# A change to a kernel

A Trainium2 kernel in raw Bass. Each change is traced through the code before it is run; then its result is given, and at the end why.

## The inputs

From the reference program:

~~~python
kernel_name = 'mk_decoder_postln_d2_seqx_r8_3a38f2'
~~~

The reference program's inputs, by name, type and shape:

~~~text
x: float32 [16, 64, 512]
ctx_4096: float32 [16, 64, 512]
mask_1x1xSxS2_ff0: float32 [1, 1, 64, 64]
L0_attn_wq: float32 [4096, 512]
L0_attn_wk: float32 [1024, 512]
L0_attn_wv: float32 [1024, 512]
L0_attn_wo: float32 [512, 4096]
L0_xattn_Wq: float32 [512, 64]
L0_xattn_Wkv: float32 [1024, 64]
L0_xattn_Wout: float32 [64, 512]
L0_xattn_b_out: float32 [64]
L0_xattn_g: float32 [1, 64, 1]
L0_ffn_gate_q: int32 [1792, 512]
L0_ffn_gate_s: float32 [1792, 4]
L0_ffn_up_q: int32 [1792, 512]
L0_ffn_up_s: float32 [1792, 4]
L0_ffn_down_q: int32 [512, 1792]
L0_ffn_down_s: float32 [512, 14]
L1_attn_w_qkv: float32 [512, 6144]
L1_attn_w_o: float32 [4096, 512]
L1_xattn_q_proj_w: float32 [4096, 512]
L1_xattn_k_proj_w: float32 [1024, 512]
L1_xattn_v_proj_w: float32 [1024, 512]
L1_xattn_o_proj_w: float32 [512, 4096]
L1_xattn_q_norm_w: float32 [128]
L1_xattn_k_norm_w: float32 [128]
L1_ffn_W_base: float32 [512, 512]
L1_ffn_b_base: float32 [512]
L1_ffn_W_gate: float32 [8, 512]
L1_ffn_W_thr: float32 [512]
L1_ffn_b_thr: float32 [1]
L1_ffn_A_w: float32 [8, 16, 512]
L1_ffn_B_w: float32 [8, 512, 16]
~~~

## The kernel

This version passes the check below. Parts that the changes do not touch are left out, as marked.

~~~python
from contextlib import ExitStack
import concourse.bass as bass
from concourse import mybir
F32 = mybir.dt.float32
F32R = mybir.dt.float32r
I32 = mybir.dt.int32
ALU = mybir.AluOpType
ACT = mybir.ActivationFunctionType
AX_X = mybir.AxisListType.X
P = 128
B, S, DM = 16, 64, 512
TOK = B * S
NT = TOK // P
KT = DM // P
NKV, G, HD = 8, 4, 128
# ... lines 16 to 22 left out
E_, R_ = 8, 16
GC = E_ * R_ + E_ + 2
# ... lines 25 to 36 left out
def schedule(rms, project, attend, last=True):
    split = [("WS", c) for c in range(G)]
    if not project:
        ev = [("WP", 7), ("T", 0)] if rms else [("T", 0), ("WP", 7)]
# ... lines 41 to 44 left out
    ev = [("U", 0), ("WP", 7), ("U", 1)] + split + [("U", 2), ("T", 0), ("U", 3)]
# ... lines 46 to 57 left out
    return ev if attend else [e for e in ev if e[0] not in ("WS", "T", "PV", "WO", "WP")]
# ... lines 59 to 70 left out
def program(nc, a):
    with ExitStack() as ctx:
# ... lines 73 to 76 left out
        X = keep("X", [P, NT * DM])
        xTh = keep("xTh", [P, KT, TOK], F32R)
        xTl = keep("xTl", [P, KT, TOK], F32R)
        cTh = keep("cTh", [P, KT, TOK], F32R)
        cTl = keep("cTl", [P, KT, TOK], F32R)
        ident = keep("ident", [P, P])
# ... lines 83 to 89 left out
        pb = [ctx.enter_context(nc.psum_tensor(f"pb{i}", [P, 512], F32)) for i in range(8)]
        xT, cT = (xTh, xTl), (cTh, cTl)
        with ExitStack() as sa:
            def sb(name, shape, dt=F32):
                return sa.enter_context(nc.sbuf_tensor(name, shape, dt))
# ... lines 95 to 126 left out
            def sb(name, shape, dt=F32):
                return sx.enter_context(nc.sbuf_tensor(name, shape, dt))
# ... lines 129 to 168 left out
            def sb(name, shape, dt=F32):
                return sf.enter_context(nc.sbuf_tensor(name, shape, dt))
# ... lines 171 to 179 left out
            f_c = sb("f_c", [P, 2, TOK])
        with ExitStack() as sg:
            def sb(name, shape, dt=F32):
                return sg.enter_context(nc.sbuf_tensor(name, shape, dt))
            NGW = KT * DM + KT * GC + DM
            g_raw = sb("g_raw", [P, NGW])
            g_h = sb("g_h", [P, NGW], F32R)
# ... lines 187 to 193 stand in the diff
            g_rec = sb("g_rec", [P, 2, NT])
            g_ad = sb("g_ad", [P, NT, E_])
            g_w = sb("g_w", [P, NT, E_])
            g_wn = sb("g_wn", [P, NT, E_])
# ... lines 198 to 205 stand in the diff
        def mm3(out, w, x, start, stop):
            (w_hi, w_lo), (x_hi, x_lo) = w, x
            nc.tensor.matmul(out, w_hi, x_hi, start=start, stop=False)
            nc.tensor.matmul(out, w_hi, x_lo, start=False, stop=False)
            return nc.tensor.matmul(out, w_lo, x_hi, start=False, stop=stop)
        def xtile(t):
            return X[:, t * DM:(t + 1) * DM] if isinstance(t, int) else X[:, bass.ds(t * DM, DM)]
# ... lines 213 to 220 left out
        ln_bn = sem("ln_bn")
# ... lines 222 to 227 left out
        xt_ready = sem("xt_ready")
        LN_NORMS = {"attn0": 0, "xattn0": 1, "ffn0": 2, "attn1": 3, "xattn1": 4, "ffn1": 5}
        XT_NORMS = {"xattn0": 0, "ffn0": 1, "attn1": 2, "xattn1": 3}
# ... lines 231 to 254 left out
        ld_w = [sem(f"ld_w{c}") for c in range(6)]
        ld_o = [sem(f"ld_o{c}") for c in range(4)]
        ld_b = sem("ld_b")
        xs = {n: sem("x_" + n) for n in (
            "w0", "w1", "w2", "wsp", "wos", "woc", "u", "u_out", "bm", "bc", "zero", "cin", "ctin0", "ctin1", "xhi", "xsp", "chi",
            "csp", "k", "kmax", "kneg", "kexp", "kt", "ekt", "g", "gt", "m", "krz", "mr", "q", "qmax", "qsub", "qexp",
            "qsum", "qrec", "qn", "qt", "qcp", "out", "oc", "osq", "var", "sd", "rd", "y", "r", "xcp")}
# ... lines 262 to 268 stand in the diff
                    "attn1": (A["x_added"], 128), "xattn1": (A["x_added"], 192)}[name]
        def dve_norm_stats(dve, name, t, src):
            n = 8 * LN_NORMS[name]
            nc.vector.bn_stats(st6[:, t, :], src).then_inc(ln_bn, 1)
            dve.wait_ge(ln_bn, n + t + 1)
            nc.vector.bn_aggr(mv[:, t, :], st6[:, t, :]).then_inc(ln_ag, 1)
            dve.wait_ge(ln_ag, n + t + 1)
            nc.vector.tensor_scalar(var_eps[:, t:t + 1], mv[:, t, 1:2], EPS, None, ALU.add).then_inc(ln_stat, 1)
        def pool_norm_root(pool, name, t):
            n = 8 * LN_NORMS[name]
# ... lines 279 to 281 left out
        def dve_normalise(dve, name, t, src, dst):
            dve.wait_ge(ln_rstd, 8 * LN_NORMS[name] + t + 1)
            nc.vector.tensor_scalar(dst, src, mv[:, t, 0:1], rstd[:, t:t + 1],
                                    ALU.subtract, ALU.mult).then_inc(ln_done, 1)
        def pe_transpose_tile(pe, name, t, bank, free):
            n = 8 * XT_NORMS[name]
            pe.wait_ge(ln_done, 8 * LN_NORMS[name] + t + 1)
            wait(pe, *free) if t < 2 else pe.wait_ge(xt_ready, n + t - 1)
            for k in range(KT):
                last = nc.tensor.transpose(bank[:, k * P:(k + 1) * P], X[:, t * DM + k * P:t * DM + (k + 1) * P],
                                           ident[:, :])
            last.then_inc(xt_done, 1)
        def act_transpose_tile(act, name, t, bank):
            n = 8 * XT_NORMS[name]
            act.wait_ge(xt_done, n + t + 1)
            nc.scalar.activation(xTh[:, :, t * P:(t + 1) * P], bank[:, :].rearrange("p (k n) -> p k n", k=KT),
                                 ACT.Copy).then_inc(xt_hi, 1)
        def dve_transpose_tile(dve, name, t, bank):
            n = 8 * XT_NORMS[name]
            dve.wait_ge(xt_hi, n + t + 1)
            nc.vector.tensor_tensor(xTl[:, :, t * P:(t + 1) * P], bank[:, :].rearrange("p (k n) -> p k n", k=KT),
                                    f32(xTh[:, :, t * P:(t + 1) * P]), ALU.subtract).then_inc(xt_ready, 1)
        class Stage:
# ... lines 305 to 310 left out
            def unit_read(self, i, u):
                if u < 0:
                    i, u = i - 1, u + 12
                if not self.rms:
                    return self.at("proj_free", 12 * i + u + 1)
                if u < 4:
                    return A["kv_free"], 4 * i + u + 1
                return A["q_free"], 8 * i + u - 3
# ... lines 319 to 331 left out
        stages = [
            Stage("attn0", 0, False, None, a["a0_in"], a["a0_out"], a["causal"], False, HD ** -0.5),
            Stage("attn1", 1, False, "ffn0", a["a1_in"], a["a1_out"], a["alibi"], True, HD ** -0.5),
            Stage("xattn1", 2, True, "attn1", a["a2_in"], a["a2_out"], a["mask"], False, 1.0),
# ... lines 336 to 338 left out
        def input_quarter(n):
            half, k = n // 2, 2 * (n % 2)
            cols = slice(half * HALF, (half + 1) * HALF)
# ... lines 342 to 346 left out
        def sp_attention(sp, st):
# ... lines 348 to 363 left out
            if st.name == "attn0":
# ... lines 365 to 370 left out
                sp.dma_start(ident[:, :], a["ident"]).then_inc(const_in, 16)
# ... lines 372 to 376 left out
            for c in range(2 if st.name == "attn0" else 0, 5):
                load_w(0, c, c)
            if st.name == "attn0":
# ... lines 380 to 405 left out
        def pe_attention(pe, st):
            def unit(i, u):
# ... lines 408 to 411 left out
                if not (isinstance(i, int) and i == 0 and u < 2):
                    wait(pe, *st.unit_read(i, u - 2))
                bank = pb[u % 2]
                w = lambda k: (wh[:, c, k, :], wl[:, c, k, :])
                if kind != "kv":
                    cols = slice(n * HALF, (n + 1) * HALF)
                    for k in range(KT):
                        if st.name == "attn0" and isinstance(i, int) and u < 2 and k % 2 == 0:
                            pe.wait_ge(x0_ready, 2 * u + k // 2 + 1)
                        last = mm3(bank[:, :], w(k), (xTh[:, k, cols], xTl[:, k, cols]), k == 0, k == KT - 1)
                else:
                    for m in range(2):
                        t = 2 * n + m
                        for k in range(KT):
                            last = mm3(bank[:, 2 * m * HD:2 * (m + 1) * HD],
# ... lines 427 to 429 left out
            def scores(i, j):
                g, n = j // 2, j % 2
                u = (4 if st.rms else 2) + j
                wait(pe, *st.unit_read(i, u))
# ... lines 434 to 452 left out
            def transpose_k(i, n):
# ... lines 454 to 458 left out
                for m in range(4):
                    last = nc.tensor.transpose(pb[7][:, m * P:(m + 1) * P], kst[:, 4 * n + m, :], ident[:, :])
                last.then_inc(A["kt_done"], 1)
            def transpose_v(i, n):
                if st.name == "attn0" and isinstance(i, int) and i == 0:
# ... lines 464 to 466 left out
                for m in range(4):
                    last = nc.tensor.transpose(pb[7][:, m * P:(m + 1) * P], vst[:, 4 * n + m, :], ident[:, :])
                last.then_inc(A["vt_done"], 1)
            def transpose_probs(i, t):
                st.need(pe, "p_ready", 8 * i + t + 1)
                st.need(pe, "pt_ready", 8 * i + t)
                for g in range(G):
                    last = nc.tensor.transpose(pb[4][:, g * P:(g + 1) * P], probs[:, t, g, :], ident[:, :])
                last.then_inc(A["t_done"], 1)
            def probs_v(i, t):
# ... lines 477 to 479 left out
                mm3(pb[5][:, :], (vh[:, t, :], vl[:, t, :]), (pth[:, :], ptl[:, :]), True,
                    True).then_inc(A["pv_done"], 1)
            def project_out(i, t):
                st.need(pe, "o_ready", 8 * i + t + 1)
                st.need(pe, "x_added", 8 * i + t)
                for g in range(G):
                    if t == 0:
                        st.need(pe, "wo_ready", 4 * i + g + 1)
                    last = mm3(pb[6][:, :], (oth[:, t % 2, g * P:(g + 1) * P], otl[:, t % 2, g * P:(g + 1) * P]),
# ... lines 489 to 510 left out
            if st.name != "attn0":
                pe.wait_ge(const_set, 2)
                pe.wait_ge(xt_ready, 8 * (2 if st.name == "attn1" else 3))
            if st.rms:
                pe.wait_ge(fs["c"], 4)
            run(0, schedule(st.rms, True, False))
            run(1, schedule(st.rms, True, True, False))
            with pe.Fori(2, NKV) as i:
                run(i, schedule(st.rms, True, True))
            i = NKV
            for kind, t in schedule(st.rms, False, True):
                run(i, [(kind, t)])
                if st.name == "attn0" and (kind, t) == ("WO", 4):
# ... lines 524 to 532 stand in the diff
                if kind == "kv":
                    for m in range(2):
                        st.need(act, "k_ss", 8 * i + 2 * n + m)
                        wait(act, *st.unit_read(i, u))
                        st.need(act, "k_ms", 4 * (i - 1) + n + 1)
                        nc.scalar.activation(junk[:, :], kst[:, 2 * n + m, :], ACT.Square,
                                             accum_out=kss[:, 2 * n + m:2 * n + m + 1]).then_inc(A["k_ss"], 1)
                    return
# ... lines 541 to 545 left out
                cols = slice(n * HALF, (n + 1) * HALF)
# ... lines 547 to 552 left out
                nc.scalar.activation(dst, pb[u % 2][:, :],
                                     ACT.Copy).then_inc(A["q_free" if st.rms else "proj_free"], 1)
            def k_scale(i, n):
                st.need(act, "kt_done", 2 * i + n + 1)
                st.need(act, "kf_ready", 1)
                nc.scalar.activation(k_sb[:, n * HALF:(n + 1) * HALF], pb[7][:, :], ACT.Copy,
                                     scale=kfac[:, 0:1]).then_inc(A["kt_ready"], 1)
            def v_high(i, n):
                st.need(act, "vt_done", 2 * i + n + 1)
                nc.scalar.activation(vh[:, 4 * n:4 * n + 4, :], pb[7][:, :].rearrange("p (t d) -> p t d", t=4),
                                     ACT.Copy).then_inc(A["v_hi"], 1)
# ... lines 564 to 567 left out
            def run(i, events):
                for kind, n in events:
# ... lines 570 to 577 left out
                    elif kind == "T":
                        st.need(act, "t_done", 8 * (i - 1) + n + 1)
                        nc.scalar.activation(pth[:, :], pb[4][:, :], ACT.Copy).then_inc(A["pt_hi"], 1)
                    elif kind == "PV":
                        st.need(act, "pv_done", 8 * (i - 1) + n + 1)
                        nc.scalar.activation(oth[:, n % 2, :], pb[5][:, :], ACT.Copy).then_inc(A["o_hi"], 1)
                    elif kind == "WS":
                        if n == 0:
                            st.need(act, "wo_done", 8 * (i - 1))
                        act.wait_ge(ld_o[n], 16 * (NKV * st.index + i))
                        nc.scalar.activation(woh[:, n, :], raw[:, n, :], ACT.Copy).then_inc(A["wo_hi"], 1)
            if st.before:
                act.wait_ge(*stage_end(st.before))
            run(0, later(schedule(st.rms, True, False), ("SC",), 1))
            run(1, later(schedule(st.rms, True, True, False), ("SC",), 1))
            with act.Fori(2, NKV) as i:
                run(i, later(schedule(st.rms, True, True), ("SC",), 1))
            for kind, t in schedule(st.rms, False, True):
                run(NKV, [(kind, t)])
                if st.name == "attn0" and (kind, t) in (("WO", 3), ("WO", 5)):
# ... lines 598 to 606 stand in the diff
                bank = pb[u % 2]
                if kind == "kv":
                    st.need(dve, "proj_done", 12 * i + u + 1)
                    st.need(dve, "v_ready", 2 * (i - 1) + n // 2 + 1)
                    kv = bank[:, :].rearrange("p (t c d) -> p t c d", t=2, c=2)
                    nc.vector.tensor_copy(kst[:, 2 * n:2 * n + 2, :], kv[:, :, 0, :])
                    nc.vector.tensor_copy(vst[:, 2 * n:2 * n + 2, :], kv[:, :, 1, :]).then_inc(A["kv_free"], 1)
            def k_mean_square(i, n):
                st.need(dve, "k_ss", 8 * i + 2 * n + 2)
                nc.vector.tensor_scalar(kms[:, 2 * n:2 * n + 2], kss[:, 2 * n:2 * n + 2], 1.0 / HD, EPS,
                                        ALU.mult, ALU.add).then_inc(A["k_ms"], 1)
# ... lines 618 to 623 left out
            def v_low(i, n):
                st.need(dve, "v_hi", 2 * i + n + 1)
                nc.vector.tensor_tensor(vl[:, 4 * n:4 * n + 4, :], pb[7][:, :].rearrange("p (t d) -> p t d", t=4),
                                        f32(vh[:, 4 * n:4 * n + 4, :]), ALU.subtract).then_inc(A["v_ready"], 1)
            def q_mean_square(i, j):
# ... lines 629 to 631 left out
                nc.vector.tensor_scalar(qms[:, 4 * n:4 * n + 4, g], pb[7][:, 0:4], 1.0 / HD, EPS,
                                        ALU.mult, ALU.add).then_inc(A["ss_out"], 1)
            def scores(i, j):
# ... lines 635 to 646 left out
                for h in range(2):
                    p0, p1 = 64 * h, 64 * h + 64
                    if st.rms:
                        last = nc.vector.tensor_tensor(
                            dst[p0:p1], bank[p0:p1, :, p0:p1],
                            hn(rq, g, n)[p0:p1].rearrange("p (t o) -> p t o", o=1).to_broadcast([64, 4, S]), ALU.mult)
                    else:
                        last = nc.vector.scalar_tensor_tensor(
                            dst[p0:p1], bank[p0:p1, :, p0:p1], st.scale, b[p0:p1].to_broadcast([64, 4, S]),
                            ALU.mult, ALU.add)
                last.then_inc(A["s_out"], 1)
                st.need(dve, "s_out", 8 * i + j + 1)
                if st.rms:
                    nc.vector.tensor_tensor(dst, dst, b.to_broadcast([P, 4, S]), ALU.add).then_inc(A["s_msk"], 1)
                    st.need(dve, "s_msk", 8 * i + j + 1)
                nc.vector.tensor_reduce(hn(smax, g, n), dst, AX_X, ALU.max).then_inc(A["s_max"], 1)
                st.need(dve, "s_max", 8 * i + j + 1)
                nc.vector.tensor_tensor(
                    dst, dst, hn(smax, g, n).rearrange("p (t o) -> p t o", o=1).to_broadcast([P, 4, S]),
                    ALU.subtract).then_inc(A["s_sub"], 1)
            def sums(i, j):
                g, n = j // 2, j % 2
                st.need(dve, "exp_done", 8 * i + j + 1)
                nc.vector.tensor_reduce(hn(ssum, g, n), hn(sc_sb, g, n), AX_X, ALU.add).then_inc(A["s_sum"], 1)
# ... lines 671 to 673 left out
                nc.vector.tensor_tensor(
                    hn(rs2, g, n), hn(rs, g, n).rearrange("p (t o) -> p t o", o=1).to_broadcast([P, 4, 2]),
                    own_half[:, :].rearrange("p (o c) -> p o c", o=1).to_broadcast([P, 4, 2]),
                    ALU.mult).then_inc(A["s_rec"], 1)
            def run(i, events):
                for kind, n in events:
# ... lines 680 to 693 left out
                    elif kind == "T":
                        st.need(dve, "pt_hi", 8 * (i - 1) + n + 1)
                        nc.vector.tensor_tensor(ptl[:, :], pb[4][:, :], f32(pth[:, :]),
                                                ALU.subtract).then_inc(A["pt_ready"], 1)
                    elif kind == "PV":
                        st.need(dve, "o_hi", 8 * (i - 1) + n + 1)
                        nc.vector.tensor_tensor(otl[:, n % 2, :], pb[5][:, :], f32(oth[:, n % 2, :]),
                                                ALU.subtract).then_inc(A["o_ready"], 1)
                    elif kind in ("WO", "WP"):
                        done = 8 * (i - (1 if kind == "WO" else 2)) + n + 1
                        st.need(dve, "wo_done", done)
                        nc.vector.tensor_tensor(xtile(n), pb[6][:, :], xtile(n), ALU.add).then_inc(A["x_added"], 1)
                    elif kind == "WS":
                        st.need(dve, "wo_hi", 4 * (i - 1) + n + 1)
                        nc.vector.tensor_tensor(wol[:, n, :], raw[:, n, :], f32(woh[:, n, :]),
                                                ALU.subtract).then_inc(A["wo_ready"], 1)
            def order(project, attend, last=True):
                ev = schedule(st.rms, project, attend, last)
                both = []
                for e in ev:
# ... lines 714 to 730 left out
            with dve.Fori(2, NKV) as i:
                run(i, order(True, True))
            for kind, t in schedule(st.rms, False, True):
                run(NKV, [(kind, t)])
                if st.name == "attn0" and (kind, t) in (("WO", 2), ("WO", 5)):
                    dve_xattn_setup(dve, int(t == 5))
                if kind == "WO":
                    st.need(dve, "x_added", 56 + t + 1)
                    dve_norm_stats(dve, st.name, t, xtile(t))
                    if t >= 1:
# ... lines 741 to 750 stand in the diff
                pool.wait_ge(ld_w[c], 16 * (NKV * st.index + i + 1))
                st.need(pool, "proj_done", 12 * (i - 1) + st.last_unit_of(c) + 1)
                src = raw[:, slot, :]
                hi, lo = (w[:, c].rearrange("p k n -> p (k n)") for w in (wh, wl))
                carry_waits(pool, pool_passed)
                nc.gpsimd.tensor_scalar(hi, src, 1.0, 0.0, ALU.mult, ALU.add).then_inc(A["w_hi"], 1)
                st.need(pool, "w_hi", 6 * i + c + 1)
                nc.gpsimd.tensor_tensor(lo, src, f32(hi), ALU.subtract).then_inc(A["w_ready"], 1)
            def split_v(i, n):
                st.need(pool, "kv_free", 4 * i + 2 * n + 2)
                st.need(pool, "pv_done", 8 * (i - 1) + 4 * n + 4)
                hi, lo, src = vh[:, 4 * n:4 * n + 4, :], vl[:, 4 * n:4 * n + 4, :], vst[:, 4 * n:4 * n + 4, :]
                carry_waits(pool, pool_passed)
                nc.gpsimd.tensor_scalar(hi, src, 1.0, 0.0, ALU.mult, ALU.add).then_inc(A["v_hi"], 1)
                st.need(pool, "v_hi", 2 * i + n + 1)
                nc.gpsimd.tensor_tensor(lo, src, f32(hi), ALU.subtract).then_inc(A["v_ready"], 1)
            def normalise(i, t):
                st.need(pool, "s_rec", 8 * i + (7 if t < 4 else 8))
                st.need(pool, "t_done", 8 * (i - 1) + t + 1)
                nc.gpsimd.tensor_tensor(
                    probs[:, t, :, :].rearrange("p g (c s) -> p g c s", c=2),
                    sc_sb[:, t, :, :].rearrange("p g (o s) -> p g o s", o=1).to_broadcast([P, G, 2, S]),
                    rs2[:, t, :, :].rearrange("p g (c o) -> p g c o", o=1).to_broadcast([P, G, 2, S]),
# ... lines 774 to 818 left out
            with pool.Fori(1, NKV - 1) as i:
                step(i, True)
            step(NKV - 1, False)
            if st.name == "xattn1":
                pool_split_ffn1(pool, 0)
                pool_split_ffn1(pool, 1)
            for t in range(NT):
                pool_norm_root(pool, st.name, t)
                if st.name == "attn0" and t == 3:
                    pool_xattn_setup(pool)
                if st.name == "attn0" and t == 5:
                    context_low(pool, 0)
                    first_input_low(pool)
                if st.name == "xattn1" and t + 2 < len(G_PARTS):
                    pool_split_ffn1(pool, t + 2)
        XB = dict(k=(pb[0], pb[7]), q=(pb[1], pb[2]), kt=pb[3], qt=pb[4], gm=pb[5], out=pb[6])
        def sp_xattn(sp):
# ... lines 836 to 841 left out
            def load(p):
# ... lines 843 to 845 left out
                if isinstance(p, int):
                    sp.wait_ge(*stage_end("attn0"))
# ... lines 848 to 855 left out
        def x_steps(new, mid, old):
            ev = [("QS", 7, 1), ("XL", 0, 0), ("OUT", 0, 1), ("KT", 7, 1), ("K", 0, 0), ("Q", 0, 0), ("QT", 6, 1)]
            ev += [("K", 1, 0), ("Q", 1, 0), ("QS", 0, 0), ("KT", 0, 0), ("QT", 7, 1), ("Y", 0, 2)]
            ev += [("K", 2, 0), ("Q", 2, 0), ("QS", 1, 0), ("KT", 1, 0), ("G", 1, 1), ("QT", 0, 0)]
            ev += [("XN", 0, 2)]
            ev += [("K", 3, 0), ("Q", 3, 0), ("QS", 2, 0), ("KT", 2, 0), ("QT", 1, 0), ("M", 1, 1)]
            ev += [("K", 4, 0), ("Q", 4, 0), ("QS", 3, 0), ("OUT", 1, 1), ("XT", 0, 2), ("KT", 3, 0), ("QT", 2, 0)]
            ev += [("OC", 0, 1), ("K", 5, 0), ("Q", 5, 0), ("QS", 4, 0), ("KT", 4, 0), ("QT", 3, 0), ("G", 0, 0)]
            ev += [("K", 6, 0), ("Q", 6, 0), ("QS", 5, 0), ("KT", 5, 0), ("QT", 4, 0), ("M", 0, 0)]
            ev += [("K", 7, 0), ("Q", 7, 0), ("QS", 6, 0), ("SP", 0, -1), ("KT", 6, 0), ("QT", 5, 0), ("VAR", 0, 1)]
# ... lines 866 to 888 left out
        def pe_xattn(pe):
            pe.wait_ge(xs["wsp"], 1)
            pe.wait_ge(xs["u_out"], 1)
            def run(p, events):
                for kind, u, age in events:
# ... lines 894 to 924 left out
                    elif kind == "G":
                        wait(pe, xs["ekt"], 8 * q + 4 * u + 4)
                        wait(pe, xs[f"ctin{u}"], 16 * (q + 1))
                        if u == 0:
                            wait(pe, xt_ready, p - 1)
# ... lines 930 to 950 left out
                    elif kind == "VAR":
                        wait(pe, xs["osq"], q + 1)
                        wait(pe, xt_ready, p - 1)
# ... lines 954 to 971 left out
        def act_xattn_setup(act, part):
            if part == 0:
                act.wait_ge(xs["w0"], 16)
                nc.scalar.activation(x_wh[:, :, :], x_wraw[:, :, :], ACT.Copy).then_inc(xs["chi"], 1)
# ... lines 976 to 983 left out
            nc.scalar.activation(x_ch[:, :], x_craw[:, :], ACT.Copy).then_inc(xs["chi"], 1)
            act.wait_ge(ln_done, 1)
            nc.scalar.activation(x_xh[:, :], xtile(0), ACT.Copy).then_inc(xs["xhi"], 1)
        def act_xattn(act):
            act.wait_ge(xs["bc"], 1)
            def split_high(q):
                wait(act, xs["cin"], 16 * (q + 1))
                wait(act, xs["k"], 8 * q)
                nc.scalar.activation(x_ch[:, :], x_craw[:, :], ACT.Copy).then_inc(xs["chi"], 1)
                wait(act, xs["q"], 8 * q)
                nc.scalar.activation(x_xh[:, :], xtile(q), ACT.Copy).then_inc(xs["xhi"], 1)
            def run(p, events):
                for kind, u, age in events:
# ... lines 997 to 1009 left out
                    elif kind == "KT":
                        wait(act, xs["kt"], 8 * q + u + 1)
                        wait(act, xs["g"], 2 * (q - 1) + b + 1)
                        nc.scalar.activation(x_ekT[:, b, :, s * P:(s + 1) * P],
                                             XB["kt"][:, :].rearrange("p (n d) -> p n d", n=4),
                                             ACT.Copy).then_inc(xs["ekt"], 1)
                    elif kind == "QT":
                        wait(act, xs["qt"], 8 * q + u + 1)
                        wait(act, xs["out"], 2 * (q - 1) + b + 1)
                        nc.scalar.activation(x_q[:, b, :, s * P:(s + 1) * P],
                                             XB["qt"][:, :].rearrange("p (h n) -> p h n", h=4),
                                             ACT.Copy).then_inc(xs["qcp"], 1)
                    elif kind == "G":
                        wait(act, xs["g"], 2 * q + u + 1)
                        nc.scalar.activation(x_gt[0:64, u, :], XB["gm"][0:64, :], ACT.Copy).then_inc(xs["gt"], 1)
# ... lines 1025 to 1039 left out
                    elif kind == "XT":
# ... lines 1041 to 1043 left out
                        nc.scalar.activation(xTh[:, :, cols], XB["gm"][:, :].rearrange("p (k n) -> p k n", k=KT),
                                             ACT.Copy).then_inc(xt_hi, 1)
                        wait(act, ln_done, 8 + q + 1)
                        nc.scalar.activation(xtile(q), x_xn[:, :], ACT.Copy).then_inc(xs["xcp"], 1)
# ... lines 1048 to 1058 left out
        def dve_xattn_setup(dve, part):
            if part == 0:
                dve.wait_ge(xs["w1"], 32)
                nc.vector.tensor_reduce(x_wos[:, :], x_wo[:, :, :], AX_X, ALU.add).then_inc(xs["wos"], 1)
                nc.vector.memset(x_eps[:, :], EPS)
                dve.wait_ge(xs["wos"], 1)
                nc.vector.scalar_tensor_tensor(
                    x_woc[:, :, :], x_wos[:, :].rearrange("p (k o) -> p k o", o=1).to_broadcast([P, 4, S]), -1.0 / S,
                    x_wo[:, :, :], ALU.mult, ALU.add).then_inc(xs["woc"], 1)
                return
            dve.wait_ge(xs["bm"], 1)
            nc.vector.tensor_tensor(x_bc[:, :], x_bg[:, 0:1], pb[2][:, 0:1], ALU.subtract).then_inc(xs["bc"], 1)
        def dve_xattn(dve):
            def run(p, events):
                for kind, u, age in events:
                    b, s = u // 4, u % 4
                    q = p - age
                    if kind == "XL":
                        wait(dve, xs["xhi"], q + 1)
                        nc.vector.tensor_tensor(x_xl[:, :], xtile(q), f32(x_xh[:, :]),
                                                ALU.subtract).then_inc(xs["xsp"], 1)
# ... lines 1080 to 1087 left out
                    elif kind == "Q":
                        bank = XB["q"][u % 2][:, :].rearrange("p (h d) -> p h d", h=XH)
                        wait(dve, xs["q"], 8 * q + u + 1)
                        nc.vector.tensor_reduce(x_qmx[:, s, :], bank, AX_X, ALU.max).then_inc(xs["qmax"], 1)
                        wait(dve, xs["qmax"], 8 * q + u + 1)
                        wait(dve, xs["qn"], 8 * q + u - 3)
                        nc.vector.tensor_tensor(
                            x_e[:, s, :].rearrange("p (h d) -> p h d", h=XH), bank,
                            x_qmx[:, s, :].rearrange("p (h o) -> p h o", o=1).to_broadcast([P, XH, XD]),
                            ALU.subtract).then_inc(xs["qsub"], 1)
                    elif kind == "QS":
                        wait(dve, xs["qexp"], 8 * q + u + 1)
                        nc.vector.tensor_reduce(x_qs[:, s, :], x_e[:, s, :].rearrange("p (h d) -> p h d", h=XH), AX_X,
                                                ALU.add).then_inc(xs["qsum"], 1)
# ... lines 1102 to 1107 left out
                    elif kind == "M":
# ... lines 1109 to 1114 left out
                        for h in range(2):
                            r = slice(64 * h, 64 * h + 64)
                            last = nc.vector.scalar_tensor_tensor(
# ... lines 1118 to 1121 left out
                    elif kind == "Y":
# ... lines 1123 to 1126 left out
                        nc.vector.tensor_tensor(x_r[:, :], x_y[:, :], xtile(q), ALU.add).then_inc(xs["r"], 1)
                        wait(dve, xs["r"], q + 1)
                        nc.vector.bn_stats(st6[:, 0, :], x_r[:, :]).then_inc(ln_bn, 1)
                        dve.wait_ge(ln_bn, 8 + q + 1)
# ... lines 1131 to 1133 left out
                        nc.vector.tensor_scalar(var_eps[:, 0:1], mv[:, 0, 1:2], EPS, None,
                                                ALU.add).then_inc(ln_stat, 1)
                    elif kind == "XN":
                        dve.wait_ge(ln_rstd, 8 + q + 1)
                        nc.vector.tensor_scalar(x_xn[:, :], x_r[:, :], mv[:, 0, 0:1], rstd[:, 0:1],
                                                ALU.subtract, ALU.mult).then_inc(ln_done, 1)
                    elif kind == "XT":
# ... lines 1141 to 1143 left out
                        nc.vector.tensor_tensor(xTl[:, :, cols], XB["gm"][:, :].rearrange("p (k n) -> p k n", k=KT),
                                                f32(xTh[:, :, cols]), ALU.subtract).then_inc(xt_ready, 1)
# ... lines 1146 to 1155 left out
        def pool_xattn_setup(pool):
            pool.wait_ge(xs["chi"], 1)
            nc.gpsimd.tensor_tensor(x_wl[:, :, :], x_wraw[:, :, :], f32(x_wh[:, :, :]),
                                    ALU.subtract).then_inc(xs["wsp"], 1)
        def context_low(pool, q):
            wait(pool, xs["chi"], q + 2)
            nc.gpsimd.tensor_tensor(x_cl[:, :], x_craw[:, :], f32(x_ch[:, :]), ALU.subtract).then_inc(xs["csp"], 1)
        def first_input_low(pool):
            pool.wait_ge(xs["xhi"], 1)
            nc.gpsimd.tensor_tensor(x_xl[:, :], xtile(0), f32(x_xh[:, :]), ALU.subtract).then_inc(xs["xsp"], 1)
        def pool_xattn(pool):
            pool.wait_ge(*stage_end("attn0"))
# ... lines 1168 to 1218 left out
        def pe_ffn0(pe, first_half):
            def step(i, units):
# ... lines 1221 to 1233 left out
                for t in range(NT):
                    wait(pe, fs["w"], 3 * i + 3)
                    wait(pe, fs["i"], 4 * i + (2 if t < 4 else 4))
                    wait(pe, fs["add"], 8 * i + t - 1)
# ... lines 1238 to 1246 left out
            pe.wait_ge(xt_ready, 8)
# ... lines 1248 to 1252 left out
        def high_weight(act, i, c):
# ... lines 1254 to 1258 left out
            nc.scalar.activation(f_wh[:, c, :], f_w[:, c, :], ACT.Copy).then_inc(fs["whi"], 1)
        def act_ffn0(act):
# ... lines 1261 to 1264 left out
            def high_hidden(i, u):
# ... lines 1266 to 1268 left out
                nc.scalar.activation(f_ih[:, m, n * HALF:(n + 1) * HALF], f_it[:, u % 2, :],
                                     ACT.Copy).then_inc(fs["ihi"], 1)
# ... lines 1271 to 1285 left out
            for t in range(NT):
                act_transpose_tile(act, "ffn0", t, pb[t % 2])
# ... lines 1288 to 1291 left out
        def dve_ffn0(dve):
# ... lines 1293 to 1297 left out
            def step(i, more, last):
# ... lines 1299 to 1304 left out
                for t in range(NT):
# ... lines 1306 to 1308 left out
                    wait(dve, fs["add"], 8 * (i - 1) + t + 1)
                    nc.vector.tensor_tensor(xtile(t), pb[4 + t % 2][:, :], xtile(t), ALU.add).then_inc(fs["add"], 1)
                    if last:
                        wait(dve, fs["add"], 8 * i + t + 1)
                        dve_norm_stats(dve, "ffn0", t, xtile(t))
                        if t >= 1:
                            dve_normalise(dve, "ffn0", t - 1, xtile(t - 1), xtile(t - 1))
# ... lines 1316 to 1320 left out
            dve_normalise(dve, "ffn0", NT - 1, xtile(NT - 1), xtile(NT - 1))
            for t in range(NT):
                dve_transpose_tile(dve, "ffn0", t, pb[t % 2])
        def low_weight(pool, i, c):
            wait(pool, fs["whi"], 3 * i + c + 1)
            nc.gpsimd.tensor_tensor(f_wl[:, c, :], f_w[:, c, :], f32(f_wh[:, c, :]),
                                    ALU.subtract).then_inc(fs["w"], 1)
        def pool_ffn0(pool):
            def low_hidden(i, u):
                n, m = u // 2, u % 2
                cols = slice(n * HALF, (n + 1) * HALF)
                wait(pool, fs["ihi"], 4 * i + u + 1)
                nc.gpsimd.tensor_tensor(f_il[:, m, cols], f_it[:, u % 2, :], f32(f_ih[:, m, cols]),
                                        ALU.subtract).then_inc(fs["i"], 1)
            def split_context(h):
                pool.wait_ge(fs["cin"], 16 * (h + 1))
                for m in range(2):
                    k = 2 * h + m
                    carry_waits(pool, pool_passed)
                    nc.gpsimd.tensor_scalar(cTh[:, k, :], f_c[:, m, :], 1.0, 0.0, ALU.mult,
                                            ALU.add).then_inc(fs["chi"], 1)
                    pool.wait_ge(fs["chi"], k + 1)
                    nc.gpsimd.tensor_tensor(cTl[:, k, :], f_c[:, m, :], f32(cTh[:, k, :]),
                                            ALU.subtract).then_inc(fs["c"], 1)
# ... lines 1345 to 1362 left out
        G_PARTS = [slice(KT * DM, KT * DM + KT * GC), slice(KT * DM + KT * GC, None)] + \
            [slice(k * DM, (k + 1) * DM) for k in range(KT)]
        def g_part(tile, k, what):
            if what == "base":
                return tile[:, k * DM:(k + 1) * DM]
            if what == "gate":
                return tile[:, KT * DM + k * GC:KT * DM + k * GC + 2 * P]
            return tile[:, KT * DM + KT * GC:]
        def sp_ffn1(sp):
            sp.wait_ge(A["sc_done"], 192)
            sp.dma_start(g_raw[:, KT * DM:KT * DM + KT * GC], a["g_gate"]).then_inc(gs["in0"], 16)
            sp.dma_start(g_raw[:, KT * DM + KT * GC:], a["g_b"]).then_inc(gs["in1"], 16)
            sp.dma_start(g_raw[:, 0:KT * DM], a["g_base"]).then_inc(gs["in2"], 16)
            sp.wait_ge(A["wo_ready"], 96)
            sp.dma_start(g_bb[:, :], a["g_bbase"].to_broadcast([P, DM])).then_inc(gs["in3"], 16)
            sp.dma_start(g_bt[:, :], a["g_bthr"].to_broadcast([P, 1])).then_inc(gs["in3"], 16)
            for t in range(NT):
                sp.wait_ge(ln_done, 8 * LN_NORMS["ffn1"] + t + 1)
# ... lines 1381 to 1383 left out
        def pool_split_ffn1(pool, n):
            cols = G_PARTS[n]
            pool.wait_ge(gs["in0"] if n == 0 else gs["in1"] if n == 1 else gs["in2"], 16)
            nc.gpsimd.tensor_scalar(g_h[:, cols], g_raw[:, cols], 1.0, 0.0, ALU.mult, ALU.add).then_inc(gs["hi"], 1)
            pool.wait_ge(gs["hi"], n + 1)
            nc.gpsimd.tensor_tensor(g_l[:, cols], g_raw[:, cols], f32(g_h[:, cols]),
                                    ALU.subtract).then_inc(gs["w"], 1)
        def pool_ffn1(pool):
            pool.wait_ge(gs["in3"], 32)
            for t in range(NT):
                pool.wait_ge(xt_done, 24 + t + 1)
                nc.gpsimd.tensor_tensor(xtile(t), xtile(t), g_bb[:, :], ALU.add).then_inc(gs["xb"], 1)
# ... lines 1396 to 1402 stand in the diff
                count[0] += 1
                dve.wait_ge(gs["ch"], count[0])
# ... lines 1405 to 1415 stand in the diff
                link(nc.vector.tensor_reduce(g_sum[:, 0, :], g_e[:, :, 0:E_], AX_X, ALU.add))
                link(nc.vector.reciprocal(g_rec[:, :, :], g_sum[:, :, :]))
                link(nc.vector.tensor_tensor(g_ad[:, :, :], g_e[:, :, 0:E_], spread(g_rec[:, 0, :], E_), ALU.mult))
                link(nc.vector.scalar_tensor_tensor(g_w[:, :, :], spread(g_rec[:, 1, :], E_), -0.125,
                                                    g_ad[:, :, :], ALU.mult, ALU.add))
                link(nc.vector.tensor_scalar(g_w[:, :, :], g_w[:, :, :], 0.0, None, ALU.max))
                link(nc.vector.tensor_reduce(g_ws[:, 0, :], g_w[:, :, :], AX_X, ALU.add))
                link(nc.vector.tensor_scalar(g_ws[:, 1, :], g_ws[:, 0, :], 0.0, None, ALU.is_equal))
# ... lines 1424 to 1513 stand in the diff
            sp_attention(sp, stages[0])
            sp_xattn(sp)
            sp_ffn0(sp)
            sp_attention(sp, stages[1])
            sp_attention(sp, stages[2])
            sp_ffn1(sp)
        @block.tensor
# ... lines 1521 to 1528 left out
        def _(act):
            for n in range(4):
                act.wait_ge(xr_in[n], 16)
                nc.scalar.activation(input_split(xTh, n), input_quarter(n)[0], ACT.Copy).then_inc(x0_hi, 1)
# ... lines 1533 to 1539 left out
        def _(dve):
            for n in range(4):
                dve.wait_ge(x0_hi, n + 1)
                nc.vector.tensor_tensor(input_split(xTl, n), input_quarter(n)[0], f32(input_split(xTh, n)),
                                        ALU.subtract).then_inc(x0_ready, 1)
# ... lines 1545 to 1561 left out
def kernel(**inputs):
# ... lines 1563 to 1568 left out
    def chunks(wq, wk, wv, order):
        q = col(wq).reshape(P, KT, NKV, G, HD).transpose(2, 3, 0, 1, 4)
        k = col(wk).reshape(P, KT, NKV, 1, HD).transpose(2, 3, 0, 1, 4)
        w = col(wv).reshape(P, KT, NKV, 1, HD).transpose(2, 3, 0, 1, 4)
        parts = {"q": q, "k": k, "v": w}
        return np.concatenate([parts[o] for o in order], axis=1).reshape(NKV, 6, P, KT * HD)
    def outs(wo):
        return wo.T.reshape(NKV, G, HD, DM)
# ... lines 1577 to 1579 left out
    nq = NKV * G * HD
# ... lines 1581 to 1596 left out
    slopes = ((2.0 ** (-8.0 / (NKV * G))) ** np.arange(1, NKV * G + 1, dtype=np.float32)).astype(np.float32)
    root = np.sqrt(np.maximum(rel, 0).astype(np.float32))
    alibi = np.where(rel[None] >= 0, -slopes[:, None, None] * root[None], np.float32(NEG)).astype(np.float32)
    alibi = alibi.reshape(NKV, G, P, S).transpose(0, 2, 1, 3).reshape(NKV, P, G * S)
    blk = np.kron(np.eye(2), np.full((S, S), 1.0 / S)).astype(np.float32)
    gate = np.concatenate([v["L1_ffn_A_w"].reshape(E_ * R_, DM), v["L1_ffn_W_gate"], v["L1_ffn_W_thr"][None],
                           np.zeros((1, DM), np.float32)], axis=0)
    up = v["L1_ffn_B_w"].transpose(0, 2, 1).reshape(E_ * R_, DM)
    data = {
# ... lines 1606 to 1610 left out
        "ident": np.eye(P, dtype=np.float32),
# ... lines 1612 to 1617 left out
        "a1_in": chunks(wqkv[:nq], wqkv[nq:nq + NKV * HD], wqkv[nq + NKV * HD:], "kqv"),
# ... lines 1619 to 1628 left out
        "g_gate": col(gate).reshape(P, KT * GC),
# ... lines 1630 to 1643 left out
~~~

## The check

Each version is built for the chip and then run in the instruction-level simulator with its race detector on. The run must end, and the outputs must be finite and agree with the reference within bounds. A version can fail by a data race, a semaphore race, a deadlock, NaN or inf, wrong values, a read of memory that it has not written, or a refusal by the build. The simulator fills memory that was never written with NaN and refuses most reads of bytes that still belong to an earlier tile. The race detector takes semaphore waits and drains, with what follows from them, as order. Queue order serves between TensorE's matmuls and transposes, except in the row-tile case below; on another engine it does not order a compute instruction's write after an earlier compute instruction's read, whatever the distance. It also counts as data races, when nothing orders them, two engines on one PSUM bank and 32-partition quadrant, reads included; two matmuls from different row tiles of one tiling mode into one bank and quadrant; and two Pool instructions in which different Q7 cores both read or both write the same 16 partitions, the cores being counted from each operand's start partition. A wait on an engine's compute instruction covers its earlier compute instructions. Most reads of SBUF or PSUM bytes last written under another tensor's name are refused, padding included.

## Change 1, to the kernel above

~~~diff
--- before.py
+++ after.py
@@ -187,7 +187,8 @@
             g_l = sb("g_l", [P, NGW], F32R)
             g_bb = sb("g_bb", [P, DM])
             g_bt = sb("g_bt", [P, 1])
-            g_hid = sb("g_hid", [P, NT, GC])
+            g_hid = sb("g_hid", [P, NT, E_ * R_])
+            g_lg = sb("g_lg", [P, NT, E_ + 2])
             g_mx = sb("g_mx", [P, NT])
             g_e = sb("g_e", [P, NT, E_ + 2])
             g_sum = sb("g_sum", [P, 2, NT])
@@ -198,8 +199,8 @@
             g_ws = sb("g_ws", [P, 2, NT])
             g_wr = sb("g_wr", [P, NT])
             g_z = sb("g_z", [P, NT, P])
-            g_zh = sb("g_zh", [P, 2, P], F32R)
-            g_zl = sb("g_zl", [P, 2, P], F32R)
+            g_zh = sb("g_zh", [P, NT, P], F32R)
+            g_zl = sb("g_zl", [P, NT, P], F32R)
             g_o = sb("g_o", [P, 4, DM])
         def f32(ap):
             return ap.bitcast(F32)
@@ -262,7 +263,7 @@
         fs = {n: sem("f_" + n) for n in (
             "in0", "in1", "in2", "dq", "whi", "w", "gu", "sg", "it", "ihi", "i", "dn", "add", "cin", "chi", "c")}
         gs = {n: sem("g_" + n) for n in (
-            "in0", "in1", "in2", "in3", "hi", "w", "p1", "ev", "ch", "exp", "z", "zt", "zhi", "zr", "p2", "res", "xb",
+            "in0", "in1", "in2", "in3", "hi", "w", "p1", "ev", "hd", "ch", "exp", "z", "zt", "zhi", "zr", "p2", "res", "xb",
             "out0", "out1", "out2", "out3")}
         def stage_end(name):
             return {"attn0": (A["x_added"], 64), "xattn0": (xs["xcp"], 8), "ffn0": (fs["add"], NF * NT),
@@ -524,9 +525,17 @@
                     pe_xattn_setup(pe)
                 if kind == "WO" and t >= 2 and st.name != "attn0":
                     pe_transpose_tile(pe, st.name, t - 2, pb[t % 2], st.unit_read(NKV, -1))
+            if st.name == "xattn1":
+                pe.wait_ge(gs["w"], 2)
+                for t in range(2):
+                    pe_gate(pe, t)
             if st.name != "attn0":
-                for t in (NT - 2, NT - 1):
-                    pe_transpose_tile(pe, st.name, t, pb[t % 2], st.unit_read(NKV, -1))
+                pe_transpose_tile(pe, st.name, NT - 2, pb[0], st.unit_read(NKV, -1))
+            if st.name == "xattn1":
+                for t in range(2, 4):
+                    pe_gate(pe, t)
+            if st.name != "attn0":
+                pe_transpose_tile(pe, st.name, NT - 1, pb[1], st.unit_read(NKV, -1))
         def act_attention(act, st):
             def unit(i, u):
                 kind, g, n = st.units[u]
@@ -598,9 +607,16 @@
                     act_xattn_setup(act, int(t == 5))
                 if kind == "WO" and t >= 2 and st.name != "attn0":
                     act_transpose_tile(act, st.name, t - 2, pb[t % 2])
+            if st.name == "xattn1":
+                for t in range(2):
+                    act_hidden(act, t)
             if st.name != "attn0":
-                for t in (NT - 2, NT - 1):
-                    act_transpose_tile(act, st.name, t, pb[t % 2])
+                act_transpose_tile(act, st.name, NT - 2, pb[0])
+            if st.name == "xattn1":
+                for t in range(2, 4):
+                    act_hidden(act, t)
+            if st.name != "attn0":
+                act_transpose_tile(act, st.name, NT - 1, pb[1])
         def dve_attention(dve, st):
             def unit(i, u):
                 kind, g, n = st.units[u]
@@ -741,10 +757,18 @@
                         dve_normalise(dve, st.name, t - 1, xtile(t - 1), xtile(t - 1))
                 if kind == "WO" and t >= 2 and st.name != "attn0":
                     dve_transpose_tile(dve, st.name, t - 2, pb[t % 2])
+            if st.name == "xattn1":
+                dve_logits(dve, 0)
             dve_normalise(dve, st.name, NT - 1, xtile(NT - 1), xtile(NT - 1))
+            if st.name == "xattn1":
+                dve_logits(dve, 1)
             if st.name != "attn0":
-                for t in (NT - 2, NT - 1):
-                    dve_transpose_tile(dve, st.name, t, pb[t % 2])
+                dve_transpose_tile(dve, st.name, NT - 2, pb[0])
+            if st.name == "xattn1":
+                for t in range(2, 4):
+                    dve_logits(dve, t)
+            if st.name != "attn0":
+                dve_transpose_tile(dve, st.name, NT - 1, pb[1])
         def pool_attention(pool, st):
             def split_chunk(i, c):
                 slot = c if c < 5 else 4
@@ -1396,7 +1420,6 @@
             for t in range(NT):
                 pool_norm_root(pool, "ffn1", t)
         def dve_ffn1(dve):
-            NG = E_ * R_
             count = [0]
             def link(ins):
                 ins.then_inc(gs["ch"], 1)
@@ -1405,11 +1428,11 @@
             def spread(per_tile, n):
                 return per_tile.rearrange("p (t o) -> p t o", o=1).to_broadcast([P, NT, n])
             def route():
-                link(nc.vector.tensor_reduce(g_mx[:, :], g_hid[:, :, NG:NG + E_], AX_X, ALU.max))
+                link(nc.vector.tensor_reduce(g_mx[:, :], g_lg[:, :, 0:E_], AX_X, ALU.max))
                 dve.wait_ge(gs["in3"], 32)
-                nc.vector.tensor_scalar(g_e[:, :, E_:E_ + 2], g_hid[:, :, NG + E_:NG + E_ + 2], g_bt[:, 0:1], -1.0,
+                nc.vector.tensor_scalar(g_e[:, :, E_:E_ + 2], g_lg[:, :, E_:E_ + 2], g_bt[:, 0:1], -1.0,
                                         ALU.add, ALU.mult)
-                nc.vector.tensor_tensor(g_e[:, :, 0:E_], g_hid[:, :, NG:NG + E_], spread(g_mx[:, :], E_),
+                nc.vector.tensor_tensor(g_e[:, :, 0:E_], g_lg[:, :, 0:E_], spread(g_mx[:, :], E_),
                                         ALU.subtract).then_inc(gs["res"], 1)
                 dve.wait_ge(gs["exp"], 1)
                 nc.vector.tensor_scalar(g_sum[:, 1, :], g_e[:, :, E_], 1.0, None, ALU.add)
@@ -1424,90 +1447,106 @@
                 link(nc.vector.tensor_tensor(g_ws[:, 0, :], g_ws[:, 0, :], g_ws[:, 1, :], ALU.add))
                 link(nc.vector.reciprocal(g_wr[:, :], g_ws[:, 0, :]))
                 link(nc.vector.tensor_tensor(g_wn[:, :, :], g_w[:, :, :], spread(g_wr[:, :], E_), ALU.mult))
-            def weigh(t):
+            def weigh(n):
+                rows = slice(4 * n, 4 * n + 4)
+                dve.wait_ge(gs["hd"], 4 * n + 4)
                 nc.vector.scalar_tensor_tensor(
-                    g_z[:, t, :].rearrange("p (e r) -> p e r", e=E_),
-                    g_hid[:, t, 0:NG].rearrange("p (e r) -> p e r", e=E_), 2.0,
-                    g_wn[:, t, :].rearrange("p (e o) -> p e o", o=1).to_broadcast([P, E_, R_]),
+                    g_z[:, rows, :].rearrange("p t (e r) -> p (t e) r", e=E_),
+                    g_hid[:, rows, :].rearrange("p t (e r) -> p (t e) r", e=E_), 2.0,
+                    g_wn[:, rows, :].rearrange("p t (e o) -> p (t e) o", o=1).to_broadcast([P, 4 * E_, R_]),
                     ALU.mult, ALU.mult).then_inc(gs["z"], 1)
-            def low_z(t):
-                dve.wait_ge(gs["zhi"], t + 1)
-                nc.vector.tensor_tensor(g_zl[:, t % 2, :], pb[6 + t % 2][:, 0:P], f32(g_zh[:, t % 2, :]),
-                                        ALU.subtract).then_inc(gs["zr"], 1)
+            def low_z(n):
+                dve.wait_ge(gs["zhi"], n + 1)
+                nc.vector.tensor_tensor(g_zl[:, 4 * n:4 * n + 4, :], pb[6 + n][:, :].rearrange("p (t n) -> p t n", t=4),
+                                        f32(g_zh[:, 4 * n:4 * n + 4, :]), ALU.subtract).then_inc(gs["zr"], 1)
             def finish(t):
                 dve.wait_ge(gs["p2"], t + 1)
                 dve.wait_ge(gs["xb"], t + 1)
-                link(nc.vector.tensor_tensor(xtile(t), pb[t % 6][:, :], xtile(t), ALU.add))
+                link(nc.vector.tensor_tensor(xtile(t), pb[t][:, :], xtile(t), ALU.add))
                 dve_norm_stats(dve, "ffn1", t, xtile(t))
             def emit(t):
                 if t >= 4:
                     dve.wait_ge(gs[f"out{t % 4}"], 16 * (t // 4))
                 dve_normalise(dve, "ffn1", t, xtile(t), g_o[:, t % 4, :])
-            for t in range(NT):
-                dve.wait_ge(gs["p1"], t + 1)
-                nc.vector.tensor_copy(g_hid[:, t, :], pb[6 + t % 2][:, 0:GC]).then_inc(gs["ev"], 1)
+            for t in range(4, NT):
+                dve_logits(dve, t)
             dve.wait_ge(gs["ev"], NT)
             route()
-            for t in range(NT):
-                weigh(t)
+            weigh(0)
+            weigh(1)
             low_z(0)
             low_z(1)
             for t in range(NT):
                 finish(t)
-                if t + 2 < NT:
-                    low_z(t + 2)
                 if t >= 1:
                     emit(t - 1)
             emit(NT - 1)
+        def dve_logits(dve, t):
+            dve.wait_ge(gs["p1"], t + 1)
+            nc.vector.tensor_copy(g_lg[:, t, :], pb[2][:, 2 * P * (t % 2) + E_ * R_:2 * P * (t % 2) + GC]
+                                  ).then_inc(gs["ev"], 1)
+        def act_hidden(act, t):
+            act.wait_ge(gs["p1"], t + 1)
+            nc.scalar.activation(g_hid[:, t, :], pb[2][:, 2 * P * (t % 2):2 * P * (t % 2) + E_ * R_],
+                                 ACT.Copy).then_inc(gs["hd"], 1)
+        def pe_gate(pe, t):
+            h = slice(t * P, (t + 1) * P)
+            pe.wait_ge(xt_ready, 24 + t + 1)
+            if t >= 2:
+                pe.wait_ge(gs["ev"], t - 1)
+                pe.wait_ge(gs["hd"], t - 1)
+            for k in range(KT):
+                last = mm3(pb[2][:, 2 * P * (t % 2):2 * P * (t % 2 + 1)], (xTh[:, k, h], xTl[:, k, h]),
+                           (g_part(g_h, k, "gate"), g_part(g_l, k, "gate")), k == 0, k == KT - 1)
+            last.then_inc(gs["p1"], 1)
         def pe_ffn1(pe):
-            def first(t):
-                h = slice(t * P, (t + 1) * P)
-                pe.wait_ge(xt_ready, 24 + t + 1)
-                if t >= 2:
-                    pe.wait_ge(gs["ev"], t - 1)
-                for k in range(KT):
-                    last = mm3(pb[6 + t % 2][:, 0:2 * P], (xTh[:, k, h], xTl[:, k, h]),
-                               (g_part(g_h, k, "gate"), g_part(g_l, k, "gate")), k == 0, k == KT - 1)
-                last.then_inc(gs["p1"], 1)
             def base(t):
                 h = slice(t * P, (t + 1) * P)
+                if t == 0:
+                    pe.wait_ge(xt_ready, 24 + NT)
+                if t == 2:
+                    pe.wait_ge(gs["ev"], NT)
+                    pe.wait_ge(gs["hd"], NT)
                 if t >= 6:
-                    pe.wait_ge(ln_bn, 8 * LN_NORMS["ffn1"] + t - 5)
+                    pe.wait_ge(gs["zr"], t - 5)
                 for k in range(KT):
-                    mm3(pb[t % 6][:, :], (xTh[:, k, h], xTl[:, k, h]),
+                    mm3(pb[t][:, :], (xTh[:, k, h], xTl[:, k, h]),
                         (g_part(g_h, k, "base"), g_part(g_l, k, "base")), k == 0, False)
-            def transpose(t):
-                pe.wait_ge(gs["z"], t + 1)
-                if t >= 2:
-                    pe.wait_ge(gs["zr"], t - 1)
-                nc.tensor.transpose(pb[6 + t % 2][:, 0:P], g_z[:, t, :], ident[:, :]).then_inc(gs["zt"], 1)
+            def transpose(n):
+                pe.wait_ge(gs["z"], n + 1)
+                for m in range(4):
+                    last = nc.tensor.transpose(pb[6 + n][:, m * P:(m + 1) * P], g_z[:, 4 * n + m, :], ident[:, :])
+                last.then_inc(gs["zt"], 1)
             def experts(t):
-                pe.wait_ge(gs["zr"], t + 1)
-                mm3(pb[t % 6][:, :], (g_zh[:, t % 2, :], g_zl[:, t % 2, :]),
+                pe.wait_ge(gs["zr"], t // 4 + 1)
+                mm3(pb[t][:, :], (g_zh[:, t, :], g_zl[:, t, :]),
                     (g_part(g_h, 0, "up"), g_part(g_l, 0, "up")), False, True).then_inc(gs["p2"], 1)
             pe.wait_ge(A["x_added"], 192)
-            pe.wait_ge(gs["w"], 2)
-            for t in range(NT):
-                first(t)
+            for t in range(4, NT):
+                pe_gate(pe, t)
             pe.wait_ge(gs["w"], len(G_PARTS))
-            for t in range(6):
+            for t in range(3):
                 base(t)
             transpose(0)
+            base(3)
             transpose(1)
-            for t in range(NT):
+            for t in range(3):
                 experts(t)
-                if t + 2 < NT:
-                    transpose(t + 2)
-                if 2 <= t < 4:
-                    base(t + 4)
+            base(4)
+            experts(3)
+            experts(4)
+            for t in range(5, NT):
+                base(t)
+                experts(t)
         def act_ffn1(act):
+            for t in range(4, NT):
+                act_hidden(act, t)
             act.wait_ge(gs["res"], 1)
             nc.scalar.activation(g_e[:, :, :], g_e[:, :, :], ACT.Exp).then_inc(gs["exp"], 1)
-            for t in range(NT):
-                act.wait_ge(gs["zt"], t + 1)
-                if t >= 2:
-                    act.wait_ge(gs["p2"], t - 1)
-                nc.scalar.activation(g_zh[:, t % 2, :], pb[6 + t % 2][:, 0:P], ACT.Copy).then_inc(gs["zhi"], 1)
+            for n in range(2):
+                act.wait_ge(gs["zt"], n + 1)
+                nc.scalar.activation(g_zh[:, 4 * n:4 * n + 4, :], pb[6 + n][:, :].rearrange("p (t n) -> p t n", t=4),
+                                     ACT.Copy).then_inc(gs["zhi"], 1)
         block = ctx.enter_context(nc.Block())
         @block.sync
         def _(sp):
~~~

### Trace

1. The hunks in order.
- Tiles: `g_hid` shrinks to `[P, NT, 128]`, new `g_lg` is `[P, NT, 10]`, `g_zh`/`g_zl` grow from 2 to NT slots.
- Semaphores: new `gs["hd"]`.
- `pe_attention`, `act_attention`, `dve_attention` tails: for "xattn1", gate work for tiles 0 to 3 is mixed with transposes 6 and 7 (pb[0], pb[1]).
- `route`: the logits come from `g_lg`.
- `weigh`, `low_z`: batches of four tiles, pb[6 + n]; `finish` uses pb[t].
- New `dve_logits`, `act_hidden`, `pe_gate`: all on pb[2], half `t % 2`; semaphores p1, ev, hd.
- `pe_ffn1`, `act_ffn1`: new order and waits, banks pb[0] to pb[7].

2. Tiles. `g_hid` plus `g_lg` hold 8·128 + 8·10 = 1104 floats, equal to the old 8·138. `g_zh` and `g_zl` grow by 6·128·4 = 3072 bytes each, 6 KiB together. The total cannot be formed because the other scopes' sizes are left out.

3. Writers and readers of the new names. `dve_logits` writes `g_lg[:, t, :]` from columns 128 to 137 of a half (`E_ * R_` to `GC`), which are 10 columns. `route` reads after `dve.wait_ge(gs["ev"], NT)`, so eight increments cover eight slots. `act_hidden` writes `g_hid[:, t, :]`, and `weigh(n)` waits for hd >= 4n + 4, which covers rows 4n to 4n + 3. Both names are fully written before they are read.

4. Do the rearranged operands in `weigh` merge legally? `"p t (e r) -> p (t e) r"` on `g_hid`: t steps 128 and e steps 16 with 8 of them, and 8·16 = 128. `g_z` has the same layout. `g_wn` steps t by 8 and e by 1, so `(t e)` is one run of 32. The shapes are [P, 32, 16] throughout, matching `4 * E_`. The narrowing of `g_hid` to 128 is what makes this merge possible.

5. Can the tails deadlock? PE: gate 0, gate 1, transpose 6, gate 2, gate 3, transpose 7. Gate 0 needs `gs["w"]` >= 2, supplied by the pool's splits 0 and 1 ahead of its norm roots, and xt_ready >= 25, supplied by the earlier transposes of the loop. Transpose 6 needs ln_done >= 47, which DVE has issued at event WO 7, before `dve_logits(dve, 0)`. DVE then does logits 0, normalise 7, logits 1, transpose tile 6, logits 2 and 3, tile 7. Gate 2 needs ev >= 1 and hd >= 1, from logits 0 and hidden 0. ACT does hidden 0, hidden 1, tile 6, hidden 2, hidden 3, tile 7. Each wait looks back to something earlier in this interleaving, so no cycle appears. In `pe_ffn1`, gates 4 to 7 need ev and hd up to 6, from `dve_logits` and `act_hidden` for tiles 0 to 5, all reachable.

6. Bank use of pb[2] by PE against its readers. `pe_gate` writes `pb[2][:, 2 * P * (t % 2):2 * P * (t % 2 + 1)]`: tile 0 in columns 0 to 255, tile 1 in columns 256 to 511 of one 2 KiB bank, all four quadrants. The guard is `if t >= 2: pe.wait_ge(gs["ev"], t - 1)` and the same on hd. Gate 1 therefore carries no wait on a reader of tile 0. Its other wait is xt_ready >= 26, satisfied earlier. Is the read of tile 0 kept away from the matmuls of tile 1? After gate 0's last matmul p1 becomes 1. `act_hidden(0)` waits `gs["p1"], t + 1` = 1 and reads pb[2] columns 0 to 127, while PE issues the twelve matmuls of gate 1 into columns 256 to 511. Nothing orders these two. The Trainium skill's page on PSUM says that guarding must be by bank and quadrant, not by address, since disjoint columns of one bank still collide.

7. A middle trip. Gate 2 waits for ev >= 1 and hd >= 1, meaning the reads of tile 0 are over. The reads of tile 1 (p1 >= 2, columns 256 to 511) need not be: gate 2 writes columns 0 to 255 of the same bank while `act_hidden(1)` or `dve_logits(1)` may be reading. The last trip, gate 7, waits for ev >= 6 and hd >= 6 and leaves tile 6's reads open likewise. The old `first` put tile t in `pb[6 + t % 2]`, two separate banks, for which a lag of two was enough; with one bank it is short by one.

8. ACT against DVE on the same bank. `act_hidden(t)` waits for p1 >= t + 1, and `dve_logits(t)` waits for p1 >= t + 1. Neither waits for the other's hd or ev. Both read pb[2], all 128 partitions. Could an indirect order exist? For tile 0, DVE's preceding wait is xt_hi >= 30 in `dve_transpose_tile(5)`, issued by ACT before `act_hidden(0)`, so it covers nothing later. ACT's next wait concerns xt_done. So the two reads are unordered, and the check counts reads by two engines in one bank and quadrant. The other paired readers seen, such as `low_z`, wait for the ACT half (`zhi`) first.

9. Accumulation bits. Gate 1's `start` on k == 0 clears the bits of the whole bank, but gate 0's group is already complete in TensorE order and its data stays. The values would be right.

10. The remaining banks. `base(0)` waits for xt_ready >= 32, so pb[0] and pb[1] are free of transposes. `base(2)` waits for ev and hd >= 8, freeing pb[2]. `transpose(n)` uses pb[6 + n] and `low_z` waits for zhi, so ACT and DVE are ordered there. `base(6)` and `base(7)` wait for zr >= 1 and 2. `experts(t)` adds with start False into its own bank, with no other `start` in that bank in between. These hold.

11. Early writes to `g_hid` and `g_lg`, before x_added reaches 192, could touch bytes of an attention buffer; the allocations are left out. This would not change the kind of fault.

12. Weighing. No build fault, deadlock or wrong value shows. Two findings concern pb[2]: PE writing one half while ACT or DVE reads the other (steps 6 and 7), and ACT and DVE reading together (step 8). The second lacks order for every tile, and the first lacks it already at tile 1. The forecast is a PSUM bank conflict, reported as a data race.

Verdict before the run: it fails with a data race (chance of passing: 3 in 100).

### Result

The version failed with a data race.

~~~text
PsumBankConflict: PSUM bank conflict (core 0): DVE READ(pb2) and the earlier PE WRITE(pb2) both use PSUM bank 2, partitions 0-31, and nothing orders them: the earlier instruction is PE instruction #10961 and engine DVE is only synchronized with PE instructions through #10949.
Prior Instruction I-6622 :  PE Matmult out=[dt.float32@pb2_set+256:[[512, 128], [1, 256]]] in=[dt.float32r@g_h_set+2462:[[3112, 128], [1, 256]], dt.float32r@xTl_set+3200:[[4096, 128], [1, 128]]] start_tensor_calc=False stop_tensor_calc=True tile_size=(128, 128) tile_position=(0, 0)  update:S[g_p1]++1
Current Instruction I-12020 : DVE TensorCopy wait:S[g_p1]>=1 out=[dt.float32@g_lg_set:[[80, 128], [1, 10]]] in=[dt.float32@pb2_set+128:[[512, 128], [1, 10]]]  update:S[g_ev]++1
~~~

## Trying a fix

Step 6 found the reported pair: `pb2_set+256` is gate 1's last write, and the `TensorCopy` at `pb2_set+128` is `dve_logits(0)` after `g_p1>=1`. #10949 to #10961 is gate 1's twelve matmuls. Steps 7 and 8 name the late lag and the ACT-DVE pair, which the repair must also order.

~~~diff
--- before.py
+++ after.py
@@ -1483,5 +1483,5 @@
             emit(NT - 1)
         def dve_logits(dve, t):
-            dve.wait_ge(gs["p1"], t + 1)
+            dve.wait_ge(gs["hd"], t + 1)
             nc.vector.tensor_copy(g_lg[:, t, :], pb[2][:, 2 * P * (t % 2) + E_ * R_:2 * P * (t % 2) + GC]
                                   ).then_inc(gs["ev"], 1)
@@ -1493,7 +1493,7 @@
             h = slice(t * P, (t + 1) * P)
             pe.wait_ge(xt_ready, 24 + t + 1)
-            if t >= 2:
-                pe.wait_ge(gs["ev"], t - 1)
-                pe.wait_ge(gs["hd"], t - 1)
+            if t >= 1:
+                pe.wait_ge(gs["ev"], t)
+                pe.wait_ge(gs["hd"], t)
             for k in range(KT):
                 last = mm3(pb[2][:, 2 * P * (t % 2):2 * P * (t % 2 + 1)], (xTh[:, k, h], xTl[:, k, h]),
~~~

Each tile now goes gate t, `act_hidden(t)`, `dve_logits(t)`, gate t + 1, so pb[2] never has two users at once. The new waits look only at earlier calls: logits 1 stands before transpose 6 on DVE, and logits 2 follows it on every engine, so no deadlock appears. Counts and space stay. The risk left is a hidden fault, such as early `g_hid` writes over attention bytes; gate 0 follows nearly all attention work, so a pass is likely. Chance of passing: 87 in 100.

The patched version passed the check.

The run confirms that the two hunks together pass; neither was tested alone, and the patched version was not run on a chip. The patch cures the fault. It gives up gate t + 1 running beside tile t's reads, and the two reads running together.

"Step 6 found the reported pair": step 6 works `act_hidden(0)`, not the DVE copy. "#10949 to #10961" is thirteen numbers; gate 1's twelve are #10950 to #10961. "Nearly all attention work" rests partly on left-out lines. "Logits 2 follows it on every engine" is loose: `dve_logits(2)` runs on DVE alone, and what follows transpose 6 on every engine is that engine's own call for tile 2.

## Why change 1 failed

The deciding rule is in the check's text, two engines on one bank and quadrant, and in the Trainium skill's PSUM page: disjoint columns of one bank × quadrant still collide, and reads against reads count too. That page measured `PSUM_COLLISION` and wrong read data, so on a chip that error and wrong data are to be expected when the accesses overlap (not run).

Before the change tile t's gate results went to `pb[6 + t % 2]`, two banks, and only DVE read them. The change put both slots into halves of pb[2] and kept the lag of two, so nothing ordered gate 1's matmuls against the reads of tile 0.

The trace in hindsight. The forecast before the run was right. Steps 6, 7 and 12 decided it. Step 6 worked the ACT reader; the message names the DVE reader of the same tile, which step 12's "ACT or DVE" includes.

Step 5 is false in "ln_done >= 47": with `"xattn1": 4` and t = 6 the wait is 8·4 + 6 + 1 = 39; the no-deadlock argument still holds. Step 8's "ACT's next wait concerns xt_done" is also inexact: after `act_hidden(0)` comes `act_hidden(1)`, which waits on p1 first; a wait on PE's p1 does not order the two reads either. In step 11, "before x_added reaches 192" can apply only to ACT's `g_hid`, since DVE makes the last x_added increment and waits for it before `dve_logits(0)` writes `g_lg`.

Step 8's second fault, ACT and DVE reading one bank unordered, appears in no message; the patched version lacks it, since `dve_logits` waits on hd. Steps 2 and 11 rest on left-out allocations; the later pass used the same tiles.

To carry over. When a change moves two PSUM ping-pong slots into halves of one bank, recount the reuse wait per bank, since in a shared quadrant each write must be ordered against every other engine's read of either half. When a second engine is added as a reader of the same bank and quadrant, check that it is ordered against the first.
